# A change to a kernel

A Trainium2 kernel in raw Bass. Each change is traced through the code before it is run; then its result is given, and at the end why.

## The inputs

From the reference program:

~~~python
kernel_name = 'mk_seq_postln_d2_jaxref_r4_19a700'
~~~

The reference program's inputs, by name, type and shape:

~~~text
L0_attn_x: float32 [4, 2048, 256]
L0_attn_Wqkvg: float32 [1024, 256]
L0_attn_bqkvg: float32 [1024]
L0_attn_wave_frequency: float32 [16]
L0_attn_wave_damping: float32 [16]
L0_attn_wave_phase: float32 [16]
L0_attn_field_coupling: float32 [16, 16]
L0_attn_Wout: float32 [256, 256]
L0_attn_bout: float32 [256]
L0_ffn_sim_matrix: float32 [256, 16]
L0_ffn_gates: float32 [16]
L0_ffn_q_proj: float32 [16, 256, 64]
L0_ffn_k_proj: float32 [16, 256, 64]
L0_ffn_v_proj: float32 [16, 256, 64]
L0_ffn_o_proj: float32 [16, 64, 256]
L1_attn_W_in: float32 [256, 1024]
L1_attn_conv_w: float32 [512, 1, 4]
L1_attn_conv_b: float32 [512]
L1_attn_W_x: float32 [512, 32]
L1_attn_W_dt: float32 [512, 512]
L1_attn_b_dt: float32 [512]
L1_attn_A_log: float32 [16]
L1_attn_D: float32 [512]
L1_attn_W_out: float32 [512, 256]
L1_ffn_router_indices: int32 [512, 2]
L1_ffn_routing_weights: float32 [512, 8]
L1_ffn_gate_up_proj: float32 [8, 256, 512]
L1_ffn_gate_up_proj_bias: float32 [8, 512]
L1_ffn_down_proj: float32 [8, 256, 256]
L1_ffn_down_proj_bias: float32 [8, 256]
~~~

## The kernel

This version passes the check below. Parts that the changes do not touch are left out, as marked.

~~~python
import math
from contextlib import ExitStack
import concourse.bass as bass
from concourse import mybir
F32 = mybir.dt.float32
F32R = mybir.dt.float32r
BF16 = mybir.dt.bfloat16
I32 = mybir.dt.int32
ALU = mybir.AluOpType
ACT = mybir.ActivationFunctionType
AX = mybir.AxisListType
P = 128
BATCH, SEQ, D = 4, 2048, 256
TILES = SEQ // P
CHUNK = 512
CHUNKS = SEQ // CHUNK
KC = D // P
EPS = 1e-5
HEADS, HD, FIELD = 16, 16, 512
LAST = FIELD - 2
EXPERTS, EHD = 16, 64
QKV = 3 * EHD
INNER, STATE, TAPS = 512, 16, 4
# ... lines 24 to 29 stand in the diff
    kpad = nc.dram_tensor("kernel_rows", (HEADS, 640), F32).ap()
    x2_dram = nc.dram_tensor("x_after_layer0", (BATCH, SEQ, D), F32).ap()
    x2T_dram = nc.dram_tensor("xT_after_layer0", (BATCH, D, SEQ), F32).ap()
    bc_dram = nc.dram_tensor("bc_rows", (2 * STATE, SEQ), F32).ap()
    top = ExitStack()
    with top:
        copies = {}
        def tile(stack, name, shape, dt=F32):
            copies[name] = copies.get(name, 0) + 1
            named = name if copies[name] == 1 else f"{name}_{copies[name]}"
            return stack.enter_context(nc.sbuf_tensor(named, shape, dt))
        sems = {}
        def sem(name):
            if name not in sems:
                sems[name] = nc.alloc_semaphore(name=name)
            return sems[name]
        def clear(names_before):
            numbers = [h.num for n, h in sems.items() if n not in names_before]
            nc.gpsimd.sem_clear(range(min(numbers), max(numbers) + 1))
# ... lines 49 to 52 left out
        PS = top.enter_context(nc.psum_tensor("PS", [P, 8 * CHUNK], F32))
        def bank(i, n=1):
            return PS[:, i * CHUNK:(i + n) * CHUNK]
# ... lines 56 to 58 left out
        half_pow = tile(top, "half_pow", [P, TILES])
        def layer_norm(name, s, tok, xT=None, tiles=TILES, tr_bank=6, times=1):
            stats = tile(s, name + "_stats", [P, tiles, 6])
# ... lines 62 to 66 left out
            tr_copied = sem(name + "_tr_copied")
            class Steps:
                done = norm_done
                copied = tr_copied
                @staticmethod
# ... lines 72 to 78 stand in the diff
                    dve.drain()
                    if times == 2:
                        dve.tensor_scalar(var[:, 4 * g:4 * g + 4], mv[:, 4 * g:4 * g + 4, 1], 1.0 + EPS, EPS * EPS,
                                          ALU.mult, ALU.add).then_inc(var_ready, 1)
                    else:
                        dve.tensor_scalar(var[:, 4 * g:4 * g + 4], mv[:, 4 * g:4 * g + 4, 1], EPS, None,
                                          ALU.add).then_inc(var_ready, 1)
                @staticmethod
                def root(pool, g):
                    pool.wait_ge(var_ready, g + 1)
                    w = slice(4 * g, 4 * g + 4)
                    pool.tensor_tensor(rstd[:, w], var[:, w], eps_pow[:, w], ALU.pow).then_inc(rstd_ready, 1)
                @staticmethod
                def scale(dve, g, to=None):
                    dve.wait_ge(rstd_ready, g + 1)
                    for i in range(4 * g, 4 * g + 4):
                        last = dve.tensor_scalar((tok if to is None else to)[:, i, :], tok[:, i, :], mv[:, i, 0:1], rstd[:, i:i + 1],
                                                 ALU.subtract, ALU.mult)
                    last.then_inc(norm_done, 1)
                @staticmethod
                def transpose(pe, g):
                    pe.wait_ge(norm_done, g + 1)
                    for p in (2 * g, 2 * g + 1):
                        if p >= 2:
                            pe.wait_ge(tr_copied, p - 1)
                        for k in range(KC):
                            for j in range(2):
                                o = bank(tr_bank + p % 2)[:, k * 256 + j * P:k * 256 + (j + 1) * P]
                                last = pe.transpose(o, tok[:, 2 * p + j, k * P:(k + 1) * P], ident[:, :])
                        last.then_inc(tr_ready, 1)
# ... lines 109 to 116 left out
        with nc.Block() as block:
            c0, c1 = sem("const_zeroed"), sem("const_ready")
            @block.gpsimd
            def _(pool):
                pool.memset(ident[:, :], 0.0)
                pool.memset(ones[:, :], 1.0)
                pool.memset(eps_pow[:, :], -0.5)
                pool.memset(half_pow[:, :], 0.5).then_inc(c0, 1)
                pool.wait_ge(c0, 1)
                pool.affine_select(out=ident[:, :], in_=ident[:, :], compare_op=ALU.not_equal, fill=1.0,
                                   base=0, pattern=[[-1, P]], channel_multiplier=1).then_inc(c1, 1)
        layer0(nc, t, out, top, tile, sem, sems, clear, release, bank, ident, ones, half_pow, layer_norm, kpad, x2_dram,
               x2T_dram)
        layer1(nc, t, out, top, tile, sem, sems, clear, bank, ident, ones, layer_norm, x2_dram, x2T_dram,
               bc_dram)
def layer0(nc, t, out, top, tile, sem, sems, clear, release, bank, ident, ones, half_pow, layer_norm, kpad, x2_dram,
           x2T_dram):
    with ExitStack() as L:
# ... lines 135 to 138 left out
        bq = tile(L, "bq", [P, 4 * KC])
        bg_half = tile(L, "bg_half", [P, KC])
        bout = tile(L, "bout", [P, D])
        toep = tile(L, "toep", [P, HEADS, FIELD])
        cct = tile(L, "cct", [P, KC, D])
        simn = tile(L, "simn", [P, KC, P])
# ... lines 145 to 147 left out
        xT = tile(L, "xT", [P, KC, SEQ])
        with ExitStack() as s:
            freq, damp, phase = (tile(s, n, [HEADS, 1]) for n in ("freq", "damp", "phase"))
            ti = tile(s, "ti", [HEADS, FIELD], I32)
            tf = tile(s, "tf", [HEADS, FIELD])
            ang = tile(s, "ang", [HEADS, FIELD])
            turns = tile(s, "turns", [HEADS, FIELD])
            decay = tile(s, "decay", [HEADS, FIELD])
            krow = tile(s, "krow", [HEADS, 640])
# ... lines 157 to 160 left out
            sim = tile(s, "sim", [P, KC, EXPERTS])
            simsq = tile(s, "simsq", [P, KC, EXPERTS])
            simr = tile(s, "simr", [P, EXPERTS])
            gts = tile(s, "gts", [P, EXPERTS])
            wmoh_in = tile(s, "wmoh_in", [P, KC, EXPERTS * QKV])
# ... lines 166 to 171 stand in the diff
            pw, m1, kst, tl = sem("setup_pow"), sem("setup_mm"), sem("kernel_stored"), sem("toep_loaded")
            with nc.Block() as block:
                @block.sync
                def _(sp):
                    for dst, name in ((freq, "wave_frequency"), (damp, "wave_damping"), (phase, "wave_phase")):
# ... lines 177 to 180 left out
                    with nc.allow_non_contiguous_dma(reason="a bias, once"):
                        sp.dma_start(bq[:, :], t["bqkvg"].rearrange("(m p) -> p m", p=P)).then_inc(small, 16)
# ... lines 183 to 185 left out
                    sp.dma_start(kpad, krow[:, :]).then_inc(kst, 16)
                    sp.dma_start(xT[:, :, :], t["xT"][0].rearrange("(k p) n -> p k n", p=P)).then_inc(big, 16)
                    sp.dma_start(bout[:, :], t["bout"].partition_broadcast(P)).then_inc(big, 16)
                    sp.dma_start(wout[:, :, :], t["WoutT"].rearrange("(k p) n -> p k n", p=P)).then_inc(big, 16)
                    sp.wait_ge(kst, 16)
                    sp.dma_start(toep[:, :, :], bass.AP(tensor=kpad.tensor, offset=0,
                                                        ap=[[1, P], [640, HEADS], [1, FIELD]])).then_inc(tl, 16)
                    sp.wait_ge(big, 16 * 4)
                @block.gpsimd
# ... lines 195 to 201 stand in the diff
                                       base=0, pattern=[[-1, P]], channel_multiplier=1).then_inc(c_mask, 1)
                    pool.wait_ge(v1, 7)
                    pool.tensor_tensor(simr[:, :], simr[:, :], half_pow[:, 0:EXPERTS], ALU.pow).then_inc(pw, 1)
                @block.scalar
                def _(act):
                    act.wait_ge(small, 16 * 7)
                    act.mul(bg_half[:, :], bq[:, 3 * KC:4 * KC], 0.5)
                    act.activation(gate_sig[:, :], gts[:, :], ACT.Tanh, scale=0.5)
                    act.activation(sm[:, 0:1], damp[:, :], ACT.Abs).then_inc(a1, 1)
                    act.wait_ge(a1, 1)
                    act.activation(sm[:, 1:2], sm[:, 0:1], ACT.Exp, scale=-1.0).then_inc(a1, 1)
                    act.wait_ge(a1, 2)
                    act.activation(sm[:, 2:3], sm[:, 1:2], ACT.Ln, bias=1.0).then_inc(a1, 1)
                    act.wait_ge(v1, 2)
                    act.activation(decay[:, :], tf[:, :], ACT.Exp, scale=sm[:, 3:4]).then_inc(a1, 1)
                    act.wait_ge(v1, 3)
                    act.activation(fc[:, :], fc[:, :], ACT.Exp, accum_out=sm[:, 6:7]).then_inc(a1, 1)
# ... lines 219 to 226 left out
                def _(dve):
# ... lines 228 to 234 left out
                    dve.tensor_scalar(sm[:, 3:4], sm[:, 3:4], -1.0, None, ALU.mult).then_inc(v1, 1)
# ... lines 236 to 287 left out
                    for k in range(KC):
                        dve.tensor_tensor(simn[:, k, 0:EXPERTS], sim[:, k, :], simr[:, :], ALU.mult)
                    dve.wait_ge(m1, 2)
                    for k in range(KC):
                        dve.tensor_tensor(cct[:, k, :].rearrange("p (i d) -> p i d", d=HD),
                                          bank(1 + k)[:, 0:HEADS].unsqueeze(2).broadcast_to([P, HEADS, HD]),
                                          dm[:, :].unsqueeze(1).broadcast_to([P, HEADS, HD]), ALU.mult)
# ... lines 295 to 300 left out
                def _(pe):
                    pe.wait_ge(sq_ready, 1)
                    for k in range(KC):
                        last = pe.matmul(bank(0)[:, 0:EXPERTS], ones[:, :], simsq[:, k, :],
                                         start=(k == 0), stop=(k == KC - 1))
                    last.then_inc(m1, 1)
                    fr = fcx[:, :, :].rearrange("i j d -> i (j d)")
                    for k in range(KC):
                        last = pe.matmul(bank(1 + k)[:, 0:HEADS], fr[:, k * P:(k + 1) * P],
                                         ident[0:HEADS, 0:HEADS], start=True, stop=True)
                    last.then_inc(m1, 1)
        outside = set(sems)
        tok = tile(L, "tok", [P, TILES, D])
        ss, rs = tile(L, "ss", [P, TILES]), tile(L, "rs", [P, TILES])
# ... lines 315 to 414 stand in the diff
                    for k in range(KC):
# ... lines 416 to 427 stand in the diff
                    for j in range(4):
                        h = c * 8 + 2 * j + e
                        last = pe.matmul(bank(4 + c)[32 * j:32 * j + 32, sc * P:FIELD], dpad[:, sc, h, :],
                                         toep[:, h, 0:FIELD - sc * P], start=(q == 0), stop=(q == len(steps) - 1),
                                         tile_position=(0, 32 * j))
                last.then_inc(cv, 1)
            pe.wait_ge(cvc, KC)
            for m in range(KC):
                for k in range(KC):
                    last = pe.matmul(bank(6 + m), cct[:, k, m * P:(m + 1) * P], conv[:, k, :],
                                     start=(k == 0), stop=(k == KC - 1))
                last.then_inc(fcr, 1)
            for i in range(TILES):
                pe.wait_ge(wd, i // 4 + 1)
                if i >= 5:
                    pe.wait_ge(su, i - 4)
                for k in range(KC):
                    last = pe.matmul(bank(i % 5)[:, 0:D],
                                     qg[:, k, i * P:(i + 1) * P], wout[:, k, :], start=(k == 0), stop=(k == KC - 1))
                last.then_inc(mm, 1)
                if i in (10, 14):
                    ln1.transpose(pe, (i - 10) // 4)
            logits(0)
            logits(1)
            ln1.transpose(pe, 2)
# ... lines 453 to 458 stand in the diff
            for g in range(TILES // 4):
                act.wait_ge(ln1.done, g + 1)
                for i in range(4 * g, 4 * g + 4):
                    if i >= 2:
                        act.wait_ge(sr, i - 1)
# ... lines 464 to 489 stand in the diff
                dve.tensor_tensor(qg[:, m, 0:LAST + 1], qg[:, m, 0:LAST + 1], bank(6 + m)[:, 0:LAST + 1], ALU.mult)
            dve.drain()
            for n in range(CHUNKS):
                at = slice(max(LAST + 1, n * CHUNK), (n + 1) * CHUNK)
# ... lines 494 to 499 stand in the diff
                    dve.tensor_tensor(tok[:, i, :], tok[:, i, :], bank(i % 5)[:, 0:D], ALU.add).then_inc(su, 1)
                ln1.statistics(dve, g)
                if g:
# ... lines 503 to 509 stand in the diff
    q_parts = tile(heads, "q_parts", [P, SEQ], F32R)
    k_hi2 = tile(heads, "k_hi2", [P, SEQ], F32R)
    k_lo = tile(heads, "k_lo", [P, SEQ], F32R)
    v = tile(heads, "v", [P, TILES, P])
    with ExitStack() as g:
# ... lines 515 to 517 left out
        sp_, lr, lt, le, lx = (sem(n) for n in ("norm_root", "logits_mm", "logits_taken", "logits", "logits_exp"))
# ... lines 519 to 532 left out
        with nc.Block() as block:
            @block.gpsimd
            def _(pool):
                pool.memset(v[:, :, EHD:P], 0.0)
                for i in range(TILES):
                    pool.wait_ge(hi, i + 1)
                    if i >= 2:
                        pool.wait_ge(pr, SLABS * (i - 1))
                    pool.tensor_tensor(xlo[:, i % 2, :, :], xT[:, :, i * P:(i + 1) * P],
                                       xhi[:, i % 2, :, :].bitcast(F32), ALU.subtract).then_inc(lo, 1)
                    if i == 1:
                        pool.memset(k_lo[:, :].bitcast(F32), 0.0).then_inc(kz, 1)
            @block.tensor
            def _(pe):
# ... lines 547 to 554 left out
                def logits(g):
                    for i in range(4 * g, 4 * g + 4):
                        at = (i - TILES // 2) * EXPERTS
# ... lines 558 to 560 left out
                    last.then_inc(lr, 1)
# ... lines 562 to 585 left out
            def _(dve):
                def low_parts(i):
                    at = slice(i * P, (i + 1) * P)
# ... lines 589 to 701 left out
    with ExitStack() as g:
# ... lines 703 to 706 left out
        scale = 1.0 / math.sqrt(EHD)
        sr, mr, pr, tr, tc, tc_first, pv, ou = (sem(n) for n in (
# ... lines 709 to 712 left out
        first = {i: min(n for n, x in enumerate(chunks) if x[0] == i) for i in range(TILES)}
        first[TILES] = len(chunks)
        with nc.Block() as block:
            @block.sync
            def _(sp):
                sp.dma_start(xT[:, :, :], t["xT"][(b + 1) % BATCH].rearrange("(k p) n -> p k n", p=P))\
                  .then_inc(sem("next_xT"), 16)
                sp.wait_ge(sem("next_xT"), 16)
# ... lines 721 to 727 left out
            def _(pe):
                def scores(i):
                    tile_q = slice(i * P, (i + 1) * P)
                    for n in range(first[i], first[i + 1]):
# ... lines 732 to 734 left out
                        at = slice(c * CHUNK, c * CHUNK + keys)
# ... lines 736 to 742 left out
                        last.then_inc(sr, 1)
# ... lines 744 to 754 left out
                for i in range(TILES):
                    if i + 1 < TILES:
                        scores(i + 1)
                    for n in range(first[i], first[i + 1]):
# ... lines 759 to 766 left out
                        last.then_inc(tr, 1)
# ... lines 768 to 771 left out
            def _(dve):
                def maximum(i):
                    for n in range(first[i], first[i + 1]):
                        _, c, keys = chunks[n]
                        dve.wait_ge(sr, n + 1)
# ... lines 777 to 783 left out
                    dve.tensor_scalar(mneg[:, i:i + 1], top, -scale, None, ALU.mult).then_inc(mr, 1)
# ... lines 785 to 794 left out
                for i in range(TILES):
# ... lines 796 to 799 left out
                    for n in range(first[i] + 1, first[i + 1]):
                        keys = chunks[n][2]
                        dve.wait_ge(tr, n + 1)
# ... lines 803 to 807 left out
            def _(act):
                for i in range(TILES):
                    act.wait_ge(mr, i + 1)
                    for n in range(first[i], first[i + 1]):
                        _, c, keys = chunks[n]
                        act.activation(prob[:, i % 2, c * CHUNK:c * CHUNK + keys], bank(c)[:, 0:keys], ACT.Exp,
                                       bias=mneg[:, i:i + 1], scale=scale, accum_out=den[:, i, c:c + 1])\
                           .then_inc(pr, 1)
                    n, keys = first[i], chunks[first[i]][2]
                    act.wait_ge(tr, n + 1)
                    if n >= 2:
                        act.wait_ge(pv, n - 1)
                    act.activation(probT[:, n % 2, 0:keys], bank(4 + n % 2)[:, 0:keys], ACT.Copy).then_inc(tc_first, 1)
    heads.close()
    with ExitStack() as g:
# ... lines 823 to 830 stand in the diff
            @block.sync
            def _(sp):
                for g in range(TILES // 4):
# ... lines 834 to 844 stand in the diff
                    if i >= 2:
                        pool.wait_ge(tr, 2 * i - 2)
                    pool.tensor_tensor(mix[:, i % 2, :, :],
                                       attn[:, i, :].unsqueeze(1).broadcast_to([P, EXPERTS, EHD]),
                                       rw[:, i, :].unsqueeze(2).broadcast_to([P, EXPERTS, EHD]), ALU.mult)\
                        .then_inc(mr, 1)
                    if i >= 6 and i % 4 == 2:
                        ln2.root(pool, (i - 6) // 4)
                ln2.root(pool, TILES // 4 - 1)
            @block.tensor
            def _(pe):
                def project(i):
                    pe.wait_ge(tc, 2 * i + 2)
                    if i >= 2:
                        pe.wait_ge(yu, i - 1)
                    for q, (x, part, k) in enumerate(passes):
                        last = pe.matmul(bank(4 + i % 2)[:, 0:D], x[:, i % 2, k, :], wo[part][:, k, :],
                                         start=(q == 0), stop=(q == len(passes) - 1))
                    last.then_inc(yr, 1)
                for i in range(TILES):
                    pe.wait_ge(mr, i + 1)
# ... lines 866 to 868 left out
                    for h in range(2):
                        for k in range(4 * h, 4 * h + 4):
                            last = pe.transpose(bank(2 * (i % 2) + h)[:, (k % 4) * P:(k % 4 + 1) * P],
                                                flat[:, k * P:(k + 1) * P], ident[:, :])
                        last.then_inc(tr, 1)
                    if i:
# ... lines 875 to 882 stand in the diff
                def add(i):
                    dve.wait_ge(yr, i + 1)
                    dve.tensor_tensor(tok[:, i, :], tok[:, i, :], bank(4 + i % 2)[:, 0:D], ALU.add).then_inc(yu, 1)
                def low_parts(i):
                    for h in range(2):
                        dve.wait_ge(th, 2 * i + h + 1)
                        if i >= 2:
                            dve.wait_ge(yr, i - 1)
# ... lines 891 to 894 left out
                for i in range(TILES):
                    low_parts(i)
                    if i:
                        add(i - 1)
                    if i and i % 4 == 0:
# ... lines 900 to 908 stand in the diff
                for i in range(TILES):
                    for h in range(2):
                        act.wait_ge(tr, 2 * i + h + 1)
                        if i >= 2:
                            act.wait_ge(yr, i - 1)
                        act.activation(mix_hi[:, i % 2, 4 * h:4 * h + 4, :],
                                       bank(2 * (i % 2) + h).rearrange("p (k n) -> p k n", k=4),
                                       ACT.Copy).then_inc(th, 1)
                    if i >= 9 and i % 4 == 1:
                        ln2.copy(act, (i - 9) // 4)
                ln2.copy(act, 2)
                ln2.copy(act, 3)
def layer1(nc, t, out, top, tile, sem, sems, clear, bank, ident, ones, layer_norm, x2_dram, x2T_dram, bc_dram):
    with ExitStack() as L:
        kept = tile(L, "kept", [P, MOE_TOK // P, D])
        with ExitStack() as W:
# ... lines 925 to 932 left out
            tok = tile(W, "tok1", [P, TILES, D])
            xT = tile(W, "x2T", [P, KC, SEQ])
            w_x_in, w_out, turned0 = shared[:, 0:2, :], shared[:, 2:4, :].rearrange("p a (c d) -> p (a c) d", d=D), shared
            first = First(sem)
            with ExitStack() as s:
# ... lines 938 to 950 left out
                def project(g, xT_ready, xT_parts, before=None, first=None):
                    return projection(nc, tile, sem, bank, ident, xT, w_x_in, w_dt, w_x, cw, cb, bdt, a_neg, bc_dram, u, dt,
                                      dtu, b_cols, turned0, tok, da, h, hc, c_sb, halo, bc, late_rows, xT_ready, xT_parts, before, first)
                def scan(g):
                    return selective_scan(nc, sem, bank, ident, tok, u, dt, dtu, b_cols, turned0, skip, a_neg, bc_dram,
                                          kept, da, h, hc, c_sb, state, late_rows)
                def finish(g, b, ahead, scanned):
                    return output(nc, b, ahead, g, tile, sem, bank, ident, tok, xT, w_z, w_x_in, w_out, t["W_in"], t["W_out"],
                                  dt, dtu, turned0, x2_dram, x2T_dram, kept, layer_norm, out, scanned)
                with ExitStack() as g:
                    J = project(g, first.xT, 1, None, first)
                    with nc.Block() as block:
                        @block.sync
                        def _(sp):
                            sp.dma_start(w_x_in[:, :, :], t["W_in"][:, 0:INNER].rearrange("(k p) n -> p k n", p=P))\
                              .then_inc(first.w_in, 16)
                            for half in range(2):
                                at = slice(half * HALF, (half + 1) * HALF)
                                sp.dma_start(xT[:, :, at], x2T_dram[BATCH - 1].rearrange("(k p) n -> p k n", p=P)[:, :, at])\
                                  .then_inc(first.xT[half], 16)
# ... lines 971 to 973 left out
                            with nc.allow_non_contiguous_dma(reason="a vector, once"):
                                sp.dma_start(dskip[:, :], t["D"].rearrange("(m p) -> p m", p=P)).then_inc(first.skip, 16)
# ... lines 976 to 979 left out
                        def _(pool):
                            J.gpsimd(pool)
                        @block.tensor
                        def _(pe):
                            J.tensor(pe)
                        @block.scalar
                        def _(act):
                            with nc.allow_non_contiguous_dma(reason="vectors, once"):
                                act.dma_start(cw[:, :, :], t["conv_w"].rearrange("(m p) j -> p m j", p=P))\
                                   .then_inc(first.conv, 16)
                                act.dma_start(cb[:, :], t["conv_b"].rearrange("(m p) -> p m", p=P)).then_inc(first.conv, 16)
                                act.dma_start(bdt[:, :], t["b_dt"].rearrange("(m p) -> p m", p=P)).then_inc(first.bias, 16)
                            act.dma_start(a_neg[:, :], t["A_log"].partition_broadcast(P)).then_inc(first.a_log, 16)
                            J.scalar(act)
                        @block.vector
                        def _(dve):
                            J.vector(dve)
                            dve.wait_ge(first.skip, 16)
                            for m in range(KI):
                                dve.tensor_scalar(skip[:, m, :], ident[:, :], dskip[:, m:m + 1], None, ALU.mult)
                clear(outside)
                with nc.Fori(0, BATCH - 1) as it:
                    with ExitStack() as g:
                        S = scan(g)
# ... lines 1004 to 1007 left out
                            def _(sp):
                                S.sync(sp)
                                O.sync(sp)
                                J.sync(sp)
                                J.stored(sp)
                            @block.gpsimd
                            def _(pool):
                                S.gpsimd(pool)
                                J.gpsimd(pool)
                                O.gpsimd(pool)
                            @block.tensor
                            def _(pe):
                                S.tensor(pe, O)
                                O.tensor(pe)
                                J.tensor(pe)
                            @block.scalar
                            def _(act):
                                S.scalar(act, O)
                                O.scalar(act)
                                J.scalar(act)
                            @block.vector
                            def _(dve):
                                S.vector(dve)
                                O.vector(dve)
                                J.vector(dve)
                    clear(outside)
                with ExitStack() as g:
                    S = scan(g)
# ... lines 1036 to 1038 left out
                        def _(sp):
                            S.sync(sp)
                            O.sync(sp)
                            O.stored(sp)
                        @block.gpsimd
                        def _(pool):
                            S.gpsimd(pool)
                            O.gpsimd(pool)
                        @block.tensor
                        def _(pe):
                            S.tensor(pe, O)
                            O.tensor(pe)
                        @block.scalar
                        def _(act):
                            S.scalar(act, O)
                            O.scalar(act)
                        @block.vector
                        def _(dve):
                            S.vector(dve)
                            O.vector(dve)
                            O.last_scale(dve)
# ... lines 1060 to 1064 left out
        self.conv, self.bias, self.a_log, self.skip = (sem(n) for n in ("taps_first", "b_dt_first", "a_log_first", "d_first"))
        self.a_exp, self.a_neg = sem("a_exp"), sem("a_neg")
        self.xT = [sem(f"first_x2T{half}") for half in range(2)]
def turned_at(turned0, dtu, q):
    return turned0[:, :, :] if q == 0 else dtu[:, :, (q - 1) * CHUNK:q * CHUNK]
def projection(nc, tile, sem, bank, ident, xT, w_x_in, w_dt, w_x, cw, cb, bdt, a_neg, bc_dram, u, dt, dtu, b_cols,
# ... lines 1071 to 1076 left out
    pr, cp, cv, uu, z = (sem(n) for n in (
# ... lines 1078 to 1082 left out
    units = [(half, m) for half in range(2) for m in range(KI)]
    U, AHEAD = 2 * KI, KI + 2
    bc_bank, dt_bank = [0, 2], [2, 0, 2, 0, 2, 0, 2, 0]
    class Steps:
# ... lines 1087 to 1099 left out
        def stored(sp):
# ... lines 1101 to 1109 left out
        def tensor(pe):
# ... lines 1111 to 1131 left out
            def bc_proj(half):
# ... lines 1133 to 1139 left out
                for k in range(KI):
                    for j in range(2):
                        n, rows = 2 * half + j, slice(2 * STATE * j, 2 * STATE * (j + 1))
# ... lines 1143 to 1278 left out
        def vector(dve):
            def conv(v):
# ... lines 1281 to 1293 left out
            def softplus(v):
                half, m = units[v]
                at = slice(half * HALF, (half + 1) * HALF)
# ... lines 1297 to 1324 left out
def selective_scan(nc, sem, bank, ident, tok, u, dt, dtu, b_cols, turned0, skip, a_neg, bc_dram, kept, da, h, hc, c_sb,
# ... lines 1326 to 1328 left out
    QUARTERS, N = CHUNKS, STATE
# ... lines 1330 to 1332 left out
    S = len(steps)
# ... lines 1334 to 1340 left out
    xt, xd, pd, br, dr, sd, sv, hr, yr, yd = (sem(n) for n in (
# ... lines 1342 to 1348 left out
    class Steps:
        all_scanned, y_kept, b_turned = (sd, KI * S), (yd, 4 * QUARTERS), (br, KI * (S - 1))
        y_kept_half, products = (yd, 4 * QUARTERS - 2), (hr, 2 * S)
        @staticmethod
        def tensor(pe, after):
            def place(x):
                kind, i, j = fills[number[x] - 4]
# ... lines 1356 to 1359 left out
            def turn(q, c):
                x = ("turn", q, c)
                place(x)
                for m in range(KI):
                    at = q * CHUNK + c * P
# ... lines 1365 to 1376 left out
            def fill(x):
                kind, i, j = x
# ... lines 1379 to 1382 left out
            def gather(s_, j):
# ... lines 1384 to 1393 left out
                if j == 1:
                    c, m = n // 4, n % 4
                    at = q * CHUNK + c * P
# ... lines 1397 to 1422 left out
        def scalar(act, after):
# ... lines 1424 to 1427 left out
            def times_b(s_, c):
# ... lines 1429 to 1434 left out
                act.activation(bt_at[s_ % 2][:, c, :], turned(q)[:, c, :], ACT.Copy,
                               scale=b_cols[:, 4 * q + c, n:n + 1]).then_inc(pd, 1)
# ... lines 1437 to 1495 left out
def output(nc, b, ahead, g, tile, sem, bank, ident, tok, xT, w_z, w_x_in, w_out, w_in_dram, w_out_dram, dt, dtu, turned0,
# ... lines 1497 to 1499 left out
    th = dtu[:, :, (CHUNKS - 1) * CHUNK:CHUNKS * CHUNK].rearrange("p (w j) n -> p w j n", w=2)
    xT_in = [sem(f"next_x2T{half}") for half in range(2)]
    pr, tr, yt, zu, mm, su, st = (sem(n) for n in ("z_proj", "z_silu", "y_turned", "z_used", "out_mm",
# ... lines 1503 to 1509 left out
    units = [(n, h) for n in range(CHUNKS) for h in range(KI // 2)]
    class Steps:
# ... lines 1512 to 1514 left out
        products = scanned.products
# ... lines 1516 to 1576 left out
        def vector(dve):
            def gate(u):
                n, h = units[u]
                at = slice(n * CHUNK, (n + 1) * CHUNK)
# ... lines 1581 to 1607 left out
        def sync(sp):
# ... lines 1609 to 1615 left out
            if ahead is not None:
                sp.dma_start(w_x_in, w_in_dram[:, 0:INNER].rearrange("(k p) n -> p k n", p=P)).then_inc(w_in_in, 16)
                for n in range(CHUNKS):
                    at = slice(n * CHUNK, (n + 1) * CHUNK)
# ... lines 1620 to 1627 left out
        def stored(sp):
            sp.wait_ge(st, 16 * TILES // 4)
    return Steps
def experts(nc, t, out, s, tile, sem, bank, ident, ones, tok, layer_norm):
    MT = MOE_TOK // P
    GU = 2 * MOE_F
    st = sem("moe_out_stored")
# ... lines 1635 to 1650 left out
    th = tile(s, "moe_th", [P, 2, KC, MOE_TOK])
    inter = tile(s, "inter", [P, 2, KC, MOE_TOK])
    inter_hi, inter_lo = (tile(s, "inter_" + part, [P, 3, KC, MOE_TOK], F32R) for part in ("hi", "lo"))
    ld, tr, xh, xl = sem("moe_loaded"), sem("x3_tr"), sem("x3_hi"), sem("x3_lo")
# ... lines 1655 to 1877 left out
~~~

## The check

Each version is built for the chip and then run in the instruction-level simulator with its race detector on. The run must end, and the outputs must be finite and agree with the reference within bounds. A version can fail by a data race, a semaphore race, a deadlock, NaN or inf, wrong values, a read of memory that it has not written, or a refusal by the build. The simulator fills memory that was never written with NaN and refuses most reads of bytes that still belong to an earlier tile.

## Change 1, to the kernel above

~~~diff
--- before.py
+++ after.py
@@ -24,6 +24,7 @@
 KI = INNER // P
 MOE_E, MOE_TOK, MOE_F = 8, 512, 256
 LIMIT, ALPHA = 7.0, 1.702
+STORES = 2 * 16 * TILES // 4
 MASKED = -1e30
 HALF = SEQ // 2
 def build_program(nc, t, out):
@@ -72,7 +73,13 @@
                 def statistics(dve, g):
                     dve.drain()
                     for i in range(4 * g, 4 * g + 4):
-                        dve.bn_stats(stats[:, i, :], tok[:, i, :])
+                        Steps.sums(dve, i)
+                    Steps.spread(dve, g)
+                @staticmethod
+                def sums(dve, i):
+                    dve.bn_stats(stats[:, i, :], tok[:, i, :])
+                @staticmethod
+                def spread(dve, g):
                     dve.drain()
                     for i in range(4 * g, 4 * g + 4):
                         dve.bn_aggr(mv[:, i, :], stats[:, i, :])
@@ -166,6 +173,7 @@
             wo_in = tile(s, "wo_in", [P, EXPERTS * EHD // P, D])
             hi_ready = sem("wmoh_hi_ready")
             small, big, c_zero, c_mask = sem("small_loaded"), sem("big_loaded"), sem("pads_zero"), sem("mask_ready")
+            stored = sem("x2_stored")
             moh_in, wo_loaded = sem("wmoh_loaded"), sem("wo_loaded")
             iota_ready, a1, v1 = sem("iota_ready"), sem("setup_act"), sem("setup_dve")
             sq_ready = sem("squares_ready")
@@ -195,7 +203,7 @@
                 def _(pool):
                     pool.iota(ti[:, :], pattern=[[1, FIELD]], base=0, channel_multiplier=0).then_inc(iota_ready, 1)
                     pool.memset(simn[:, :, EXPERTS:P], 0.0)
-                    pool.memset(krow[:, :], 0.0)
+                    pool.memset(krow[:, :], 0.0).then_inc(stored, STORES)
                     pool.memset(causal[:, :], 0.0).then_inc(c_zero, 1)
                     pool.wait_ge(c_zero, 1)
                     pool.affine_select(out=causal[:, :], in_=causal[:, :], compare_op=ALU.is_ge, fill=MASKED,
@@ -315,100 +323,77 @@
         with nc.Fori(0, BATCH) as b:
             with ExitStack() as s:
                 wave_branch(nc, t, b, s, tile, sem, bank, ident, tok, xT, wqkvg, bq, bg_half, bout, wout, toep,
-                            cct, layer_norm, simn, half_pow, ss, rs, tl)
+                            cct, layer_norm, simn, half_pow, ss, rs, tl, stored)
+            nc.gpsimd.sem_clear(stored)
             with ExitStack() as s:
                 head_mixture(nc, t, b, s, tile, sem, bank, ident, half_pow, tok, xT, wmoh, wo, simn, gate_sig, causal,
                              ident_bf, ss, rs,
-                             layer_norm, x2_dram, x2T_dram)
+                             layer_norm, x2_dram, x2T_dram, stored)
             clear(outside)
+        with nc.Block() as block:
+            @block.sync
+            def _(sp):
+                sp.wait_ge(stored, STORES)
         release(outside)
 def wave_branch(nc, t, b, s, tile, sem, bank, ident, tok, xT, wqkvg, bq, bg_half, bout, wout, toep, cct,
-                layer_norm, simn, half_pow, ss, rs, toep_loaded):
+                layer_norm, simn, half_pow, ss, rs, toep_loaded, stored):
     qg = tile(s, "qg", [P, KC, SEQ])
     dep = tile(s, "dep", [P, KC, FIELD])
     tail = tile(s, "tail", [P, KC, CHUNKS])
     dpad = tile(s, "dpad", [P, 4, HEADS, 32])
     conv = tile(s, "conv", [P, KC, FIELD])
     lastg = tile(s, "lastg", [P, KC])
-    first = s.enter_context(ExitStack())
-    dep_late = tile(first, "dep_late", [P, 2, CHUNK])
-    tmp = tile(first, "feat_tmp", [P, 2, 5, CHUNK])
-    qf = tile(first, "qf", [P, 2, CHUNK])
-    proj, feat, used = sem("proj_ready"), sem("feat_ready"), sem("proj_used")
+    dep_late = tile(s, "dep_late", [P, 2, CHUNK])
+    tmp = tile(s, "feat_tmp", [P, 2, 5, CHUNK])
+    qf = tile(s, "qf", [P, 2, CHUNK])
+    sq = tile(s, "sq", [P, 2, D])
+    ln1 = layer_norm("ln1", s, tok, xT)
+    kvp, qgp, kf, qgf = sem("kv_proj"), sem("qg_proj"), sem("k_feat"), sem("qg_feat")
+    vu, qu, rv, dz, tb = sem("v_used"), sem("q_used"), sem("cells_reversed"), sem("pads_cleared"), sem("tok_biased")
+    tr, trc, cv, cvc, fcr = (sem(n) for n in ("dep_tr", "dep_copied", "conv_ready", "conv_copied", "field_ready"))
+    wd, mm, su = sem("wave_done"), sem("wout_ready"), sem("wout_used")
+    sr, sp_, lr = (sem(n) for n in ("norm_sums", "norm_root", "logits_mm"))
     units = [(c, n) for c in range(KC) for n in range(CHUNKS)]
     with nc.Block() as block:
         @block.sync
         def _(sp):
+            sp.wait_ge(stored, STORES)
             sp.dma_start(tok[:, :, :], t["x"][b].rearrange("(i p) d -> p i d", p=P)).then_inc(sem("tok_in"), 16)
             sp.wait_ge(sem("tok_in"), 16)
         @block.gpsimd
         def _(pool):
-            pool.memset(dpad[:, :, :, :], 0.0)
+            pool.wait_ge(stored, STORES)
+            pool.memset(dpad[:, :, :, :], 0.0).then_inc(dz, 1)
             pool.wait_ge(sem("tok_in"), 16)
             pool.tensor_tensor(tok[:, :, :], tok[:, :, :], bout[:, :].unsqueeze(1).broadcast_to([P, TILES, D]),
-                               ALU.add)
+                               ALU.add).then_inc(tb, 1)
+            def norm(g):
+                w = slice(4 * g, 4 * g + 4)
+                pool.wait_ge(sr, 4 * g + 4)
+                pool.tensor_tensor(rs[:, w], ss[:, w], half_pow[:, w], ALU.pow).then_inc(sp_, 1)
+            for g in range(TILES // 4):
+                ln1.root(pool, g)
+                if g >= 2:
+                    norm(g - 2)
+            norm(TILES // 4 - 2)
+            norm(TILES // 4 - 1)
         @block.tensor
         def _(pe):
-            for u, (c, n) in enumerate(units):
-                if u >= 2:
-                    pe.wait_ge(used, u - 1)
-                for kind in range(4):
+            def products(u, kinds, ready):
+                c, n = units[u]
+                for kind in kinds:
                     m = kind * KC + c
                     for k in range(KC):
                         last = pe.matmul(bank(4 * (u % 2) + kind), wqkvg[:, k, m * P:(m + 1) * P],
                                          xT[:, k, n * CHUNK:(n + 1) * CHUNK], start=(k == 0), stop=(k == KC - 1))
-                last.then_inc(proj, 1)
-        @block.scalar
-        def _(act):
-            for u, (c, n) in enumerate(units):
-                act.wait_ge(proj, u + 1)
+                last.then_inc(ready, 1)
+            for u in range(len(units)):
                 if u >= 2:
-                    act.wait_ge(used, u - 1)
-                w = u % 2
-                q, k, g = bank(4 * w), bank(4 * w + 1), bank(4 * w + 3)
-                act.activation(tmp[:, w, 0, :], q, ACT.Exp, bias=bq[:, c:c + 1])
-                act.activation(tmp[:, w, 1, :], q, ACT.Relu, bias=bq[:, c:c + 1])
-                act.activation(tmp[:, w, 2, :], k, ACT.Exp, bias=bq[:, KC + c:KC + c + 1])
-                act.activation(tmp[:, w, 3, :], k, ACT.Relu, bias=bq[:, KC + c:KC + c + 1])
-                act.activation(tmp[:, w, 4, :], g, ACT.Tanh, bias=bg_half[:, c:c + 1], scale=0.5)\
-                   .then_inc(feat, 1)
-        @block.vector
-        def _(dve):
-            def reverse(c, sc):
-                cells = dep[:, c, sc * P:(sc + 1) * P]
-                dve.tensor_copy(conv[:, c, sc * P:(sc + 1) * P],
-                                bass.AP(tensor=cells.tensor, offset=cells.offset + P - 1,
-                                        ap=[list(cells.ap[0]), [-1, P]]))
-            for u, (c, n) in enumerate(units):
-                w, at = u % 2, slice(n * CHUNK, (n + 1) * CHUNK)
-                dve.wait_ge(feat, u + 1)
-                dve.drain()
-                dve.scalar_tensor_tensor(qf[:, 0, :], tmp[:, w, 0, :], 1.0, tmp[:, w, 1, :], ALU.min, ALU.add)
-                dve.scalar_tensor_tensor(qf[:, 1, :], tmp[:, w, 2, :], 1.0, tmp[:, w, 3, :], ALU.min, ALU.add)
-                dve.drain()
-                dve.scalar_tensor_tensor(qg[:, c, at], tmp[:, w, 4, :], 1.0, qf[:, 0, :], ALU.add, ALU.mult)
-                deposit = dep[:, c, :] if n == 0 else dep_late[:, w, :]
-                dve.scalar_tensor_tensor(deposit, bank(4 * w + 2), bq[:, 2 * KC + c:2 * KC + c + 1],
-                                         qf[:, 1, :], ALU.add, ALU.mult).then_inc(used, 1)
-                dve.drain()
-                dve.tensor_reduce(tail[:, c, n:n + 1], deposit[:, LAST if n == 0 else 0:CHUNK], AX.X, ALU.add)
-                if n == 0:
-                    for sc in range(FIELD // P - 1):
-                        reverse(c, sc)
-                if n == CHUNKS - 1:
-                    dve.drain()
-                    dve.tensor_reduce(dep[:, c, LAST:LAST + 1], tail[:, c, :], AX.X, ALU.add)
-                    dve.drain()
-                    reverse(c, FIELD // P - 1)
-    tr, trc, cv, cvc, fcr = (sem(n) for n in ("dep_tr", "dep_copied", "conv_ready", "conv_copied", "field_ready"))
-    wd, mm, su = sem("wave_done"), sem("wout_ready"), sem("wout_used")
-    sr, sp_, lr = (sem(n) for n in ("norm_sums", "norm_root", "logits_mm"))
-    first.close()
-    sq = tile(s, "sq", [P, 2, D])
-    ln1 = layer_norm("ln1", s, tok, xT)
-    with nc.Block() as block:
-        @block.tensor
-        def _(pe):
+                    pe.wait_ge(vu, u - 1)
+                products(u, (1, 2), kvp)
+                if u >= 2:
+                    pe.wait_ge(qgf, u - 1)
+                products(u, (0, 3), qgp)
             def logits(g):
                 pe.wait_ge(ln1.copied, 2 * g + 2)
                 for i in range(4 * g, 4 * g + 4):
@@ -416,12 +401,20 @@
                         last = pe.matmul(bank(5)[:, i * EXPERTS:(i + 1) * EXPERTS], xT[:, k, i * P:(i + 1) * P],
                                          simn[:, k, 0:EXPERTS], start=(k == 0), stop=(k == KC - 1))
                 last.then_inc(lr, 1)
+            pe.wait_ge(vu, 7)
+            pe.wait_ge(qgf, 7)
             for sc in range(4):
+                if sc == 0:
+                    pe.wait_ge(rv, 7)
+                elif sc == 3:
+                    pe.wait_ge(rv, 8)
                 for c in range(KC):
                     last = pe.transpose(bank(sc)[:, c * P:(c + 1) * P], conv[:, c, sc * P:(sc + 1) * P], ident[:, :])
                 last.then_inc(tr, 1)
             pe.wait_ge(trc, 4)
             pe.wait_ge(toep_loaded, 16)
+            pe.wait_ge(vu, 8)
+            pe.wait_ge(qgf, 8)
             for c in range(KC):
                 steps = [(0, 0)] + [(e, sc) for sc in range(1, 4) for e in range(2)] + [(1, 0)]
                 for q, (e, sc) in enumerate(steps):
@@ -453,6 +446,23 @@
             ln1.transpose(pe, 3)
         @block.scalar
         def _(act):
+            for u, (c, n) in enumerate(units):
+                w = u % 2
+                q, k, g = bank(4 * w), bank(4 * w + 1), bank(4 * w + 3)
+                act.wait_ge(kvp, u + 1)
+                if u == 0:
+                    act.wait_ge(stored, STORES)
+                if u >= 2:
+                    act.wait_ge(vu, u - 1)
+                act.activation(tmp[:, w, 2, :], k, ACT.Exp, bias=bq[:, KC + c:KC + c + 1])
+                act.activation(tmp[:, w, 3, :], k, ACT.Relu, bias=bq[:, KC + c:KC + c + 1]).then_inc(kf, 1)
+                act.wait_ge(qgp, u + 1)
+                if u >= 2:
+                    act.wait_ge(qu, u - 1)
+                act.activation(tmp[:, w, 0, :], q, ACT.Exp, bias=bq[:, c:c + 1])
+                act.activation(tmp[:, w, 1, :], q, ACT.Relu, bias=bq[:, c:c + 1])
+                act.activation(tmp[:, w, 4, :], g, ACT.Tanh, bias=bg_half[:, c:c + 1], scale=0.5)\
+                   .then_inc(qgf, 1)
             for c in range(KC):
                 act.wait_ge(cv, c + 1)
                 act.activation(conv[:, c, :], bank(4 + c), ACT.Copy).then_inc(cvc, 1)
@@ -464,26 +474,57 @@
                     act.activation(sq[:, i % 2, :], tok[:, i, :], ACT.Square, accum_out=ss[:, i:i + 1])\
                        .then_inc(sr, 1)
                 ln1.copy(act, g)
-        @block.gpsimd
-        def _(pool):
-            def norm(g):
-                w = slice(4 * g, 4 * g + 4)
-                pool.wait_ge(sr, 4 * g + 4)
-                pool.tensor_tensor(rs[:, w], ss[:, w], half_pow[:, w], ALU.pow).then_inc(sp_, 1)
-            for g in range(TILES // 4):
-                ln1.root(pool, g)
-                if g >= 2:
-                    norm(g - 2)
-            norm(TILES // 4 - 2)
-            norm(TILES // 4 - 1)
         @block.vector
         def _(dve):
+            def reverse(c, sc):
+                cells = dep[:, c, sc * P:(sc + 1) * P]
+                return dve.tensor_copy(conv[:, c, sc * P:(sc + 1) * P],
+                                       bass.AP(tensor=cells.tensor, offset=cells.offset + P - 1,
+                                               ap=[list(cells.ap[0]), [-1, P]]))
+            def deposit_unit(u):
+                c, n = units[u]
+                w = u % 2
+                dve.wait_ge(kf, u + 1)
+                if u == 0:
+                    dve.wait_ge(stored, STORES)
+                dve.drain()
+                dve.scalar_tensor_tensor(qf[:, 1, :], tmp[:, w, 2, :], 1.0, tmp[:, w, 3, :], ALU.min, ALU.add)
+                dve.drain()
+                deposit = dep[:, c, :] if n == 0 else dep_late[:, w, :]
+                dve.scalar_tensor_tensor(deposit, bank(4 * w + 2), bq[:, 2 * KC + c:2 * KC + c + 1],
+                                         qf[:, 1, :], ALU.add, ALU.mult).then_inc(vu, 1)
+                dve.drain()
+                dve.tensor_reduce(tail[:, c, n:n + 1], deposit[:, LAST if n == 0 else 0:CHUNK], AX.X, ALU.add)
+                if n == 0:
+                    for sc in range(FIELD // P - 1):
+                        reverse(c, sc).then_inc(rv, 1)
+                if n == CHUNKS - 1:
+                    dve.drain()
+                    dve.tensor_reduce(dep[:, c, LAST:LAST + 1], tail[:, c, :], AX.X, ALU.add)
+                    dve.drain()
+                    reverse(c, FIELD // P - 1).then_inc(rv, 1)
+            def gate_unit(u):
+                c, n = units[u]
+                w, at = u % 2, slice(n * CHUNK, (n + 1) * CHUNK)
+                dve.wait_ge(qgf, u + 1)
+                dve.scalar_tensor_tensor(qf[:, 0, :], tmp[:, w, 0, :], 1.0, tmp[:, w, 1, :], ALU.min, ALU.add)
+                dve.drain()
+                dve.scalar_tensor_tensor(qg[:, c, at], tmp[:, w, 4, :], 1.0, qf[:, 0, :], ALU.add, ALU.mult)\
+                   .then_inc(qu, 1)
+            U = len(units)
+            for u in range(U):
+                deposit_unit(u)
+                if u < U - 1:
+                    gate_unit(u)
+            dve.wait_ge(dz, 1)
             for sc in range(4):
                 dve.wait_ge(tr, sc + 1)
                 src = bank(sc)[:, 0:D].rearrange("p (j e d) -> p j e d", e=2, d=HD)
                 dst = dpad[:, sc, :, :].rearrange("p (j e) c -> p j e c", e=2)
                 dve.tensor_copy(dst[:, :, 0, 0:HD], src[:, :, 0, :])
                 dve.tensor_copy(dst[:, :, 1, HD:2 * HD], src[:, :, 1, :]).then_inc(trc, 1)
+            gate_unit(U - 1)
+            dve.drain()
             for m in range(KC):
                 dve.wait_ge(fcr, m + 1)
                 dve.tensor_copy(lastg[:, m:m + 1], bank(6 + m)[:, LAST:LAST + 1])
@@ -494,6 +535,7 @@
                 for m in range(KC):
                     op = dve.tensor_scalar(qg[:, m, at], qg[:, m, at], lastg[:, m:m + 1], None, ALU.mult)
                 op.then_inc(wd, 1)
+            dve.wait_ge(tb, 1)
             for g in range(TILES // 4):
                 for i in range(4 * g, 4 * g + 4):
                     dve.wait_ge(mm, i + 1)
@@ -503,7 +545,7 @@
                     ln1.scale(dve, g - 1)
             ln1.scale(dve, TILES // 4 - 1)
 def head_mixture(nc, t, b, s, tile, sem, bank, ident, half_pow, tok, xT, wmoh, wo, simn, gate_sig, causal, ident_bf,
-                 ss, rs, layer_norm, x2_dram, x2T_dram):
+                 ss, rs, layer_norm, x2_dram, x2T_dram, stored):
     rw = tile(s, "rw", [P, TILES, EXPERTS])
     attn = tile(s, "attn", [P, TILES, EHD])
     heads = s.enter_context(ExitStack())
@@ -823,8 +865,8 @@
         x2T = tile(g, "x2T_out", [P, KC, SEQ])
         mix = tile(g, "mix", [P, 2, EXPERTS, EHD])
         mix_hi, mix_lo = (tile(g, n, [P, 2, 8, P], F32R) for n in ("mix_hi", "mix_lo"))
-        mr, tr, th, tc, yr, yu, st = (sem(n) for n in (
-            "mix_ready", "mix_tr", "mix_hi_ready", "mix_lo_ready", "o_ready", "o_used", "x2_stored"))
+        mr, tr, th, tc, yr, yu = (sem(n) for n in (
+            "mix_ready", "mix_tr", "mix_hi_ready", "mix_lo_ready", "o_ready", "o_used"))
         passes = [(x, part, k) for k in range(8) for x, part in ((mix_hi, 0), (mix_hi, 1), (mix_lo, 0))]
         ln2 = layer_norm("ln2", g, tok, x2T)
         with nc.Block() as block:
@@ -834,11 +876,10 @@
                     rows = slice(4 * g * P, 4 * (g + 1) * P)
                     sp.wait_ge(ln2.done, g + 1)
                     sp.dma_start(x2_dram[b][rows, :].rearrange("(i p) d -> p i d", p=P),
-                                 tok[:, 4 * g:4 * g + 4, :]).then_inc(st, 16)
+                                 tok[:, 4 * g:4 * g + 4, :]).then_inc(stored, 16)
                     sp.wait_ge(ln2.copied, 2 * g + 2)
                     sp.dma_start(x2T_dram[b].rearrange("(k p) n -> p k n", p=P)[:, :, rows],
-                                 x2T[:, :, rows]).then_inc(st, 16)
-                sp.wait_ge(st, 2 * 16 * TILES // 4)
+                                 x2T[:, :, rows]).then_inc(stored, 16)
             @block.gpsimd
             def _(pool):
                 for i in range(TILES):
@@ -875,8 +916,8 @@
                         project(i - 1)
                     if i >= 9 and i % 4 == 1:
                         ln2.transpose(pe, (i - 9) // 4)
+                ln2.transpose(pe, 2)
                 project(TILES - 1)
-                ln2.transpose(pe, 2)
                 ln2.transpose(pe, 3)
             @block.vector
             def _(dve):
@@ -900,9 +941,16 @@
                         ln2.statistics(dve, i // 4 - 1)
                         if i > 4:
                             ln2.scale(dve, i // 4 - 2)
+                    if i == TILES - 2:
+                        ln2.scale(dve, TILES // 4 - 2)
+                    if i == TILES - 1:
+                        dve.drain()
+                        for n in range(TILES - 4, TILES - 1):
+                            ln2.sums(dve, n)
                 add(TILES - 1)
-                ln2.statistics(dve, TILES // 4 - 1)
-                ln2.scale(dve, TILES // 4 - 2)
+                dve.drain()
+                ln2.sums(dve, TILES - 1)
+                ln2.spread(dve, TILES // 4 - 1)
                 ln2.scale(dve, TILES // 4 - 1)
             @block.scalar
             def _(act):
~~~

### Trace

1. Hunks in order.
- `STORES = 2 * 16 * TILES // 4` = 128.
- `statistics` splits into `sums` and `spread`.
- `stored` ("x2_stored") is created in setup, and the `krow` memset adds 128 to it.
- The Fori body gains `nc.gpsimd.sem_clear(stored)`, and a block waiting on `stored` follows the loop.
- `wave_branch` merges two blocks. `dep_late`, `tmp` and `qf` live in `s`. Semaphores `proj`, `feat`, `used` become `kvp`, `qgp`, `kf`, `qgf`, `vu`, `qu`, `rv`, `dz`, `tb`; banks 0-7 are involved.
- `head_mixture`: stores increment `stored` and the final wait goes. `ln2.transpose(pe, 2)`, `ln2.scale` of group 2 and part of the group 3 statistics move earlier.

2. `Steps.sums` inside a static method resolves when called, since `Steps` is local to `layer_norm`. `statistics` still runs drain, four `bn_stats`, drain, `bn_aggr`. Unchanged callers see the same sequence.

3. Value of `stored`. Setup leaves 128. In iteration 0, sync, gpsimd, scalar and vector wait for 128; then it is cleared. Eight DMAs (g = 0..3, two each) add 16 each, again 128. No intermediate value is used, which respects the Trainium skill's DMA warning that only a full count says that data landed when transfers share a semaphore. The last iteration leaves 128 for the block after the loop.

4. Does `clear(outside)` wipe `stored` while stores are in flight? It selects names absent from `outside`, and `outside = set(sems)` runs after setup created `stored`. It clears a number range, but the selected semaphores are allocated later. `stored` survives.

5. Can the new clear race a wait or increment? All four waits lie inside the block that ends before it. The first DMA increment is in the last block of `head_mixture`, behind earlier blocks that gpsimd joins after its clear. Ordered. The operand is a handle rather than a range, and the memset increment is 128; no printed line refuses either.

6. Removed wait: stores may still read `tok` and `x2T` in the next iteration. First SBUF writers there: sync loads `tok` after `sp.wait_ge(stored, STORES)`; pool clears `dpad` after its own wait; scalar writes `tmp` after `stored` at u = 0; vector waits at u = 0 before `qf`, `dep`, `tail`, `conv`. PE writes only PSUM. Every reuse is covered. Layer 1 reads of `x2_dram` follow the block with the final wait.

7. Projection, u = 0, 1: banks 0-3, then 4-7, no waits needed. At u = 2, PE waits `vu` >= 1 before banks 1 and 2: deposit 0 has read bank 2, and it waited `kf` >= 1, so bank 1 was read too. It waits `qgf` >= 1 before banks 0 and 3, and unit 0's q and g reads are complete. At u = 7 the waits are 6 and 6, covering unit 5. Each kind writes its own bank.

8. `tmp` reuse at u = 2: parts 2, 3 after `vu` >= 1. The `qf[:, 1]` operation that reads them is followed by a drain before the incrementing instruction. Parts 0, 1, 4 come after `qu` >= 1, where the increment is on the operation reading part 4, after a drain behind parts 0, 1. At u = 7, `qu` >= 6 is met by gate 5.

9. `qf[:, 0]` has no drain before `gate_unit`. Is gate u-1 still reading it? `deposit_unit(u)` executes drains between. For gate 7, deposit 7 supplies them. `dep_late` of unit u is rewritten at u+2 at the earliest, many drains later. `LAST` = 510 falls in cell block 3, so reversing blocks 0-2 at n = 0 is final.

10. `rv`: c=0 gives 3, then 4; c=1 gives 7 at u = 4 and 8 at u = 7. PE transposes blocks 0-2 after 7 and block 3 after 8. It also needs `vu` >= 7 and `qgf` >= 7, so unit 6 has released banks 0-3. Before writing banks 4 and 5 it waits `vu` >= 8 and `qgf` >= 8; this also frees banks 6 and 7 of unit 7.

11. Is there a cycle from postponing gate 7? Of the gates, Scalar's unit 7 needs only gate 5 (`qu` >= 6), so postponing gate 7 does not keep `qgf` from 8. Vector waits `tr` 1..4, which PE issues after `rv` 7, the last of them after `rv` 8 from deposit 7. PE then needs `trc` 4 and no gate 7. Vector finishes gate 7, drains, then waits `fcr`. No cycle. `qg` for unit 7 precedes its readers through `wd`.

12. `dpad` zeroes: `dz`, vector copies, `trc`, PE. ACT overwrites `conv` after `cv`, later than PE's transposes. ACT overwrites `xT` in `ln1.copy` only after PE transposes that complete after all projections; the skill's TensorE page gives matmul completion in program order. `tok`: pool bias raises `tb`, vector waits it before adding. Pool reaches `ln1.root` after bias, without needing anything later.

13. End of `ln2`. At i = 14 vector issues `scale(2)`, needing `rstd_ready` 3. Pool issues `root(2)` at i = 14 after mix 14; `var_ready` 3 came from vector at i = 12. At i = 15, add(14), drain, `sums` 12-14; then add(15), drain, `sums` 15, `spread(3)`. All four stats entries are written before `bn_aggr`.

14. PE `transpose(2)` before `project(15)`: `norm_done` 3 comes at vector i = 14, which needs only `project(13)`. Pairs p = 4, 5 need `tr_copied` 3 and 4, given by ACT's `copy(1)` at i = 13. `project(15)` needs `tc` 32 from `low_parts(15)`, which needs ACT i = 15, before `copy(2)`. `transpose(3)` then waits 5 and 6 from `copy(2)`. No circular wait.

15. Space: the wave stack now holds 32,808 (`qg`, `dep`, `tail`, `dpad`, `conv`, `lastg`) + 28,672 (`dep_late`, `tmp`, `qf`) + 2,048 (`sq`) + about 640 for `ln1`, near 64,168 bytes. Visible persistent tiles `toep` 32,768, `xT` and `tok` 16,384 each, `cct` 2,048, `simn` and `bout` 1,024 each add about 69,600. The weight declarations are left out. Plausible split weights (about 75,800) and small tiles reach near 211,700 against about 212,800, so growth of about 3 KB over the former first-block peak is tight. The exact total cannot be formed, and the printed lines show no overflow.

16. Weighing: no ordering, bank or count fault was found. The riskiest new access is wave tiles overwriting `x2T` during its late store, closed by `wait_ge(stored, STORES)` on each writing engine. Residual doubt rests on space and builder acceptance. The forecast is a pass.

Verdict before the run: it passes the check (chance of passing: 79 in 100).

### Result

The version passed the check. It also gave the right result on a Trainium2 chip.

## Why change 1 passed

A near version failed with a data race:

~~~text
RaceCondition: Single-core race (core 0)
READ(tok) without proper synchronization with prior op WRITE(tok) which is DVE instruction #725, but this READ is only synchronized with DVE instructions through #724.
Prior Instruction I-4395 : DVE TensorTensor wait:S[o_ready]>=14 out=[dt.float32@tok_set+3328:[[4096, 128], [1, 256]]] in=[dt.float32@tok_set+3328:[[4096, 128], [1, 256]], dt.float32@PS_set+2560:[[4096, 128], [1, 256]]] op=AluOpType.add  update:S[o_used]++1
Current Instruction I-4410 : DVE BNStats out=[dt.float32@ln2_stats_set+78:[[96, 128], [1, 6]]] in=[dt.float32@tok_set+3328:[[4096, 128], [1, 256]]] 
~~~

From that version to this one:

~~~diff
--- before.py
+++ after.py
@@ -945,4 +945,5 @@
                         ln2.scale(dve, TILES // 4 - 2)
                     if i == TILES - 1:
+                        dve.drain()
                         for n in range(TILES - 4, TILES - 1):
                             ln2.sums(dve, n)
~~~

The place most easily broken is the early `ln2.sums` at `i == TILES - 1`. Vector runs `add(14)` and then reads `tok` tiles 12, 13 and 14 with `bn_stats`. The added `dve.drain()` finishes those adds first. A second drain precedes `ln2.sums(dve, TILES - 1)`, and the one in `spread` precedes `bn_aggr`.

The near version lacked only the first drain. Its message names I-4395, the `add(13)` (wait `o_ready` 14, offset 3328 = 13 × 256), and I-4410, the `BNStats` of the same tile. The Vector instructions were known complete only through #724, one short of #725. That fits the indirect chain: `add(14)` waits for `project(14)`, which waits `tc` 30 and `yu` 13. This covers `low_parts(14)` and `add(12)`, likely why tile 12 was not reported; the increments of `tc` are left out. The add of tile 14 was exposed as well.

The rule comes from the message and agrees with the Trainium skill's VectorE page: Vector order alone does not make a same-engine read after write safe. That page also says one intervening Vector operation removed the staleness it measured. Several stand between this pair, so harm to the near version on a chip is not shown; not run.

The trace in hindsight. The forecast was right. Step 13 decided it by placing the drain between `add(14)` and `sums` 12-14, but it did not say that the drain is what orders those reads, and step 16 named another access as riskiest.

Step 14 is false at "needs only `project(13)`". Vector's `low_parts(14)` also waits `th` 29 and 30, and `scale(2)` waits `rstd_ready` 3. `th` is raised by Scalar after PE's transposes of tile 14, and `rstd_ready` by Pool's `root(2)`; neither needs PE's `transpose(2)`, so no cycle follows.

Step 15 rested on left-out weight declarations and a guessed total. The pass settles the doubts about space and builder acceptance, the increment of 128 included.

To carry over. When Vector statistics are moved up to just behind the adds that write their input, check for a `dve.drain()`, or a wait that covers the last add, between that add and the first `bn_stats`; a semaphore chain through another engine may cover only the older adds.
